# A change to a kernel

A Trainium2 kernel in Tile for eight cores. Each change is traced through the code before it is run; then its result is given, and at the end why.

## The inputs

From the reference program:

~~~python
kernel_name = 'mk_prb_d1_jaxref_r8_148c53'
~~~

The reference program's inputs, by name, type and shape, before any split over the cores:

~~~text
L0_attn_x: bfloat16 [8, 256, 256]
L0_attn_w_qkv: bfloat16 [768, 256]
L0_attn_b_qkv: bfloat16 [768]
L0_attn_w_o: bfloat16 [256, 256]
L0_attn_b_o: bfloat16 [256]
L0_ffn_gate_w: bfloat16 [64, 256]
L0_ffn_w_gate_up: bfloat16 [64, 352, 256]
L0_ffn_w_down: bfloat16 [64, 256, 176]
L0_ffn_ws_gate_up: bfloat16 [704, 256]
L0_ffn_ws_down: bfloat16 [256, 352]
~~~

## The kernel

This version passes the check below.

~~~python
import concourse.bass as bass
from concourse import mybir
BF = mybir.dt.bfloat16
F32 = mybir.dt.float32
ALU = mybir.AluOpType
AF = mybir.ActivationFunctionType
ET = mybir.EngineType
GROUPS = [list(range(8))]
C = 48
NSL = 8 * C
BIG = 3.0e38
def input_shard_spec():
    ax = ("core_a", "core_b", "hbm")
    return {
        "L0_attn_x": (ax, None, None),
    }
def kernel(tc, ins, outs):
    Kern(tc, ins, outs[0]).run()
class Kern:
    def __init__(self, tc, ins, out):
        self.tc, self.nc, self.ins, self.out = tc, tc.nc, ins, out
    def f(self):
        return self.ps.tile([128, 512], F32, name="psb", tag="b")
    three, turn = False, 0
    def lend(self):
        self.turn += 1
        return self.three and self.turn % 3 == 0
    def b(self):
        if self.lend():
            return self.accf.bitcast(BF)
        return self.pt.tile([128, 1024], BF, name="ptb", tag="t")
    def ft(self):
        if self.lend():
            return self.accf
        return self.pt.tile([128, 512], F32, name="ptf", tag="t")
    def warm(self, n):
        for _ in range(n):
            self.nc.tensor.matmul(self.accf, self.ones[:], self.wz[:], start=True, stop=True)
    def cp(self, eng, o, i):
        if eng is self.nc.scalar:
            eng.copy(o, i)
        else:
            eng.tensor_copy(o, i)
    def tile(self, shape, dt, name):
        return self.sb.tile(shape, dt, name=name)
    def loads(self):
        nc, ins, tile = self.nc, self.ins, self.tile
        S, A = nc.sync, nc.scalar
        self.x = tile([128, 2, 256], BF, "x")
        S.dma_start(out=self.x[:], in_=ins["L0_attn_x"].rearrange("o (t p) f -> p (o t) f", p=128))
        self.gw = tile([64, 256], BF, "gw")
        S.dma_start(out=self.gw[:], in_=ins["L0_ffn_gate_w"][:, :])
        self.wqkv = tile([128, 6, 256], BF, "wqkv")
        wq = ins["L0_attn_w_qkv"].rearrange("(t p) f -> p t f", p=128)
        S.dma_start(out=self.wqkv[:], in_=wq)
        bq = ins["L0_attn_b_qkv"]
        self.bqk16 = tile([128, 4], BF, "bqk16")
        A.dma_start(out=self.bqk16[:], in_=bq[0:512].rearrange("(t p) -> p t", p=128))
        self.wgu = ins["L0_ffn_w_gate_up"].rearrange("e (u r) f -> r e u f", u=2)
        self.wd = ins["L0_ffn_w_down"].rearrange("e (p i) f -> p e i f", i=2)
        self.wguA = tile([112, 8, 2, 256], BF, "wguA")
        self.wguB = tile([128, 8, 256], BF, "wguB")
        self.wdn = tile([128, 8, 2, 176], BF, "wdn")
        base = S.partition_id() * 8
        for ep in range(4):
            self.load_pair(base, ep)
            if ep == 0:
                self.bv = tile([128, 256], BF, "bv")
                S.dma_start(out=self.bv[:], in_=bq[512:768].rearrange("(o f) -> o f", o=1).broadcast_to([128, 256]))
            if ep == 1:
                self.wo = tile([128, 2, 256], BF, "wo")
                S.dma_start(out=self.wo[:], in_=ins["L0_attn_w_o"].rearrange("(p i) f -> p i f", i=2))
        self.wsg = tile([128, 6, 256], BF, "wsg")
        wsg = ins["L0_ffn_ws_gate_up"]
        S.dma_start(out=self.wsg[:, 0:5], in_=wsg[0:640].rearrange("(t p) f -> p t f", p=128))
        S.dma_start(out=self.wsg[:, 5], in_=wsg[576:704])
        self.wsd = tile([128, 2, 352], BF, "wsd")
        S.dma_start(out=self.wsd[:], in_=ins["L0_ffn_ws_down"].rearrange("(p i) f -> p i f", i=2))
        self.bo = tile([128, 256], BF, "bo")
        S.dma_start(out=self.bo[:], in_=ins["L0_attn_b_o"].rearrange("(o f) -> o f", o=1).broadcast_to([128, 256]))
    def load_pair(self, base, ep):
        S = self.nc.sync
        e2 = slice(2 * ep, 2 * ep + 2)
        src = bass.ds(base + 2 * ep, 2)
        for u in range(2):
            S.dma_start(out=self.wguA[:, e2, u], in_=self.wgu[0:112, src, u])
        for u in range(2):
            S.dma_start(out=self.wguB[64 * u:64 * u + 64, e2], in_=self.wgu[112:176, src, u])
        S.dma_start(out=self.wdn[:, e2], in_=self.wd[:, src])
    def consts(self):
        nc, tile = self.nc, self.tile
        P, V = nc.gpsimd, nc.vector
        self.ones = tile([128, 128], BF, "ones")
        V.memset(self.ones[:], 1.0)
        scr = tile([128, 2], F32, "scre")
        V.memset(scr[:], 0.0)
        self.nc.scalar.activation(scr[:], scr[:], AF.Exp)
        self.wz = tile([128, 512], BF, "wz")
        V.memset(self.wz[:], 0.0)
        self.mhalf = tile([128, 2], F32, "mhalf")
        V.memset(self.mhalf[:], -0.5)
        self.Lx = tile([128, 2, 66], F32, "Lx")
        V.memset(self.Lx[:, :, 64:66], BIG)
        self.vaug = tile([128, 2, 16, 17], BF, "vaug")
        V.memset(self.vaug[:, :, :, 16:17], 1.0)
        self.ident = tile([128, 128], BF, "ident")
        P.affine_select(out=self.ident[:], in_=self.ones[:], compare_op=ALU.is_equal, fill=0.0, base=0,
                        pattern=[[-1, 128]], channel_multiplier=1)
        self.pidx = tile([128, 2], mybir.dt.int32, "pidx")
        P.iota(self.pidx[:], pattern=[[16, 2]], base=0, channel_multiplier=1)
        self.tri = tile([128, 128], BF, "tri")
        P.affine_select(out=self.tri[:], in_=self.ones[:], compare_op=ALU.is_gt, fill=0.0, base=0,
                        pattern=[[1, 128]], channel_multiplier=-1)
        self.iota = tile([128, 32, 8], BF, "iota")
        P.iota(self.iota[:], pattern=[[1, 32], [0, 8]], base=-64, channel_multiplier=0,
               allow_small_or_imprecise_dtypes=True)
    def consts2(self):
        nc, tile = self.nc, self.tile
        P = nc.gpsimd
        self.thr = tile([128, 3, 64], F32, "thr")
        P.memset(self.thr[:, 0:2], 32.0)
        P.memset(self.thr[:, 2], float(C))
        self.cvi = tile([128, 2], mybir.dt.int32, "cvi")
        P.iota(self.cvi[:], pattern=[[128, 2]], base=0, channel_multiplier=1)
        self.cv = tile([128, 2, 256], BF, "cv")
        P.memset(self.cv[:], -64.0)
        self.at = tile([128, 2, 16, 16], BF, "at")
        P.memset(self.at[:], 0.0)
        self.a1 = [tile([128, C, 8], BF, "a1_%d" % i) for i in range(3)]
        for a1 in self.a1:
            P.memset(a1[0:64], 0.0)
    def parity(self):
        V, tile = self.nc.vector, self.tile
        pm = tile([128, 2], mybir.dt.int32, "pmi")
        V.tensor_scalar(pm[:], self.pidx[:], 16, None, ALU.bitwise_and)
        self.par = tile([128, 2], F32, "par")
        V.tensor_scalar(self.cvi[:], self.cvi[:], 3, None, ALU.arith_shift_right)
        self.cvf = tile([128, 2], F32, "cvf")
        V.tensor_copy(self.cvf[:], self.cvi[:])
        V.tensor_scalar(self.par[:], pm[:], 1.0 / 16.0, None, ALU.mult)
    def logits(self):
        nc, tile = self.nc, self.tile
        V, A, P, T = nc.vector, nc.scalar, nc.gpsimd, nc.tensor
        p1, p2 = self.b(), self.b()
        for h in range(2):
            for t in range(2):
                T.transpose(p1[:, h * 256 + t * 128:h * 256 + t * 128 + 128], self.x[:, t, h * 128:h * 128 + 128],
                            self.ident[:])
        for h in range(2):
            T.transpose(p2[:, h * 64:h * 64 + 64], self.gw[:, h * 128:h * 128 + 128], self.ident[0:64, 0:64])
        xg = tile([128, 512], BF, "xg")
        gwT = tile([128, 2, 64], BF, "gwT")
        A.copy(xg[:], p1[:, 0:512])
        V.tensor_copy(gwT[:].rearrange("p a b -> p (a b)"), p2[:, 0:128])
        gT = [gwT[:, h] for h in range(2)]
        self.pl = pl = self.f()
        self.warm(2)
        for h in range(2):
            T.matmul(pl[:, 128:192], self.ones[:], gT[h], start=(h == 0), stop=(h == 1))
        for t in range(2):
            for h in range(2):
                T.matmul(pl[:, t * 64:t * 64 + 64], xg[:, h * 256 + t * 128:h * 256 + t * 128 + 128], gT[h],
                         start=(h == 0), stop=(h == 1))
    def stats(self):
        nc, tile = self.nc, self.tile
        V, P = nc.vector, nc.gpsimd
        st6 = tile([128, 2, 6], F32, "st6")
        self.mv = mv = tile([128, 2, 2], F32, "mv")
        for t in range(2):
            V.bn_stats(st6[:, t], self.x[:, t])
        for t in range(2):
            V.bn_aggr(mv[:, t], st6[:, t])
        var2 = tile([128, 2], F32, "var2")
        V.tensor_scalar(var2[:], mv[:, :, 1], 1e-5, None, ALU.add)
        self.nm = nm = tile([128, 2], F32, "nm")
        V.tensor_scalar(nm[:], mv[:, :, 0], -1.0, None, ALU.mult)
        self.rstd = rstd = tile([128, 2], F32, "rstd")
        P.tensor_tensor(rstd[:], var2[:], self.mhalf[:], ALU.pow)
    def topk(self):
        nc, tile = self.nc, self.tile
        V, A, pl, nm = nc.vector, nc.scalar, self.pl, self.nm
        sg = tile([128, 64], F32, "sgs")
        V.tensor_copy(sg[:], pl[:, 128:192])
        v8 = tile([128, 2, 8], F32, "v8")
        for t in range(2):
            V.scalar_tensor_tensor(self.Lx[:, t, 0:64], sg[:], nm[:, t:t + 1], pl[:, t * 64:t * 64 + 64], ALU.mult, ALU.add)
        for t in range(2):
            V.max(v8[:, t], self.Lx[:, t, 0:64])
        self.nb = nb = tile([128, 2], F32, "nb")
        V.scalar_tensor_tensor(nb[:], v8[:, :, 0], -1.0, self.rstd[:], ALU.mult, ALU.mult)
        V.memset(v8[:, :, 6:8], BIG)
        rep = tile([128, 2, 66], F32, "rep")
        for t in range(2):
            V.match_replace(rep[:, t], v8[:, t], self.Lx[:, t], -BIG)
        self.M = M = tile([128, 2, 64], BF, "M")
        V.tensor_tensor(M[:], rep[:, :, 0:64], self.Lx[:, :, 0:64], ALU.not_equal)
        self.xn = xn = tile([128, 2, 256], BF, "xn")
        for t in range(2):
            nc.gpsimd.tensor_scalar(xn[:, t], self.x[:, t], nm[:, t:t + 1], self.rstd[:, t:t + 1], ALU.add, ALU.mult)
    def positions(self):
        nc, tile = self.nc, self.tile
        V, T, M = nc.vector, nc.tensor, self.M
        self.pp = pp = self.f()
        self.warm(2)
        T.matmul(pp[:, 0:128], self.tri[:], M[:].rearrange("p t e -> p (t e)"), start=True, stop=True)
        T.matmul(pp[:, 128:256], self.ones[:], M[:].rearrange("p t e -> p (t e)"), start=True, stop=True)
        for t in range(2):
            T.matmul(pp[:, 256:320], self.ones[:], M[:, t], start=(t == 0), stop=(t == 1))
        Mn = tile([128, 64], BF, "Mn")
        V.tensor_scalar(Mn[:], M[:, 1], -1.0, None, ALU.mult)
        self.posm = posm = tile([128, 2, 8, 8], BF, "posm")
        for t in range(2):
            V.scalar_tensor_tensor(posm[:, t].rearrange("p j d -> p d j"),
                                   pp[:, t * 64:t * 64 + 64].rearrange("p (d j) -> p d j", d=8),
                                   (-64.0, 33.0)[t], (M[:, 0], Mn[:])[t].rearrange("p (d j) -> p d j", d=8),
                                   ALU.add, ALU.mult)
        self.S = tile([128, 2, 8, 32, 8], BF, "S")
    def onehot(self, jp):
        js = slice(2 * jp, 2 * jp + 2)
        for t in range(2):
            self.nc.vector.tensor_tensor(self.S[:, t, js], self.posm[:, t, js].unsqueeze(2).broadcast_to([128, 2, 32, 8]),
                                         self.iota[:].unsqueeze(1).broadcast_to([128, 2, 32, 8]), ALU.is_equal)
    def overflow(self):
        V, tile = self.nc.vector, self.tile
        self.over = tile([128, 3, 64], F32, "over")
        V.tensor_tensor(self.over[:], self.pp[:, 128:320].rearrange("p (a b) -> p a b", a=3), self.thr[:], ALU.is_gt)
        self.ovft = tile([128, 1], F32, "ovft")
        self.ovf = self.ovft[:]
    def exps(self):
        A, tile = self.nc.scalar, self.tile
        self.E = tile([128, 2, 64], F32, "E")
        self.Z = tile([128, 2], F32, "Z")
        for t in range(2):
            A.activation(self.E[:, t], self.Lx[:, t, 0:64], AF.Exp, bias=self.nb[:, t:t + 1], scale=self.rstd[:, t:t + 1],
                         accum_out=self.Z[:, t:t + 1])
    def weights(self):
        V, tile = self.nc.vector, self.tile
        over = self.over
        sm = tile([128, 2], F32, "sm")
        self.EM = EM = tile([128, 2, 64], F32, "EM")
        for t in range(2):
            V.scalar_tensor_tensor(EM[:, t], self.E[:, t], 0.0, self.M[:, t], ALU.add, ALU.mult, accum_out=sm[:, t:t + 1])
        V.reduce_max(self.ovf, over[:].rearrange("p a b -> p (a b)"), axis=mybir.AxisListType.X)
        den = tile([128, 2], F32, "den")
        V.scalar_tensor_tensor(den[:], self.Z[:], 1e-20, sm[:], ALU.mult, ALU.add)
        self.rden = tile([128, 2], F32, "rden")
        ok = tile([128, 1], F32, "ok")
        V.tensor_scalar(ok[:], self.ovf, -1.0, 1.0, ALU.mult, ALU.add)
        V.reciprocal(self.rden[:], den[:])
        self.rok = tile([128, 2], F32, "rok")
        V.tensor_scalar(self.rok[:], self.rden[:], ok[:, 0:1], None, ALU.mult)
    def weights_b(self):
        V, tile, EM, rok = self.nc.vector, self.tile, self.EM, self.rok
        self.W = tile([128, 2, 8, 8], BF, "W")
        for t in range(2):
            V.tensor_scalar(self.W[:, t].rearrange("p j d -> p d j"), EM[:, t].rearrange("p (d j) -> p d j", d=8),
                            rok[:, t:t + 1], None, ALU.mult)
    def gather(self, jp, engs, units=(0, 1, 2, 3), warm=0):
        T = self.nc.tensor
        for u in units:
            jj, h = u // 2, u % 2
            j = 2 * jp + jj
            pg = self.f()
            if u == 0:
                self.warm(warm)
            for t in range(2):
                T.matmul(pg[:, t * 128:t * 128 + 256], self.xn[:, t, h * 128:h * 128 + 128],
                         self.S[:, t, j].rearrange("p c d -> p (c d)"), start=(t == 0), stop=(t == 1),
                         skip_group_check=True)
            self.cp(engs[u], self.xs[:, jp, :, h, jj, :].rearrange("p d c -> p c d"),
                    pg[:, 0:NSL].rearrange("p (c d) -> p c d", c=C))
    def send_x(self, jp):
        cc = self.cc
        inc = cc.remote_dma_broadcast_einops(
            self.xr[:, jp].rearrange("p r h j c -> p r (h j c)"), self.xs[:, jp].rearrange("p d h j c -> p d (h j c)"),
            remote_sem=cc.sems[jp], rearrange="R p S f -> S p R f")
        cc.wait_inc(cc.sems[jp], inc, acquire=[self.xr[:, jp]])
    def slots_by_row(self):
        T, V, S = self.nc.tensor, self.nc.vector, self.nc.sync
        p1 = self.b()
        for w, src in enumerate((self.posm, self.W)):
            T.transpose(p1[:, w * 128:w * 128 + 128], src[:].rearrange("p t j d -> p (t j d)"), self.ident[:])
        pw = self.tile([128, 2, 128], BF, "pw")
        V.tensor_copy(pw[:], p1[:, 0:256].rearrange("p (a b) -> p a b", a=2))
        scr = self.dr.tile([8, 16, 256], BF, name="scr")
        S.dma_start(out=scr[:].rearrange("d a f -> a d f"), in_=pw[:].rearrange("p w m -> p (w m)"))
        self.PW = self.tile([128, 2, 8, 2, 128], BF, "PW")
        S.dma_start(out=self.PW[:].rearrange("p t j w m -> p (t j w m)"),
                    in_=scr[:].rearrange("d a f -> d (a f)").unsqueeze(0).broadcast_to([16, 8, 4096]))
    def comb(self, j):
        V, P = self.nc.vector, self.nc.gpsimd
        ge = self.tile([128, 2, 2, 128], BF, "ge%d" % j)
        V.tensor_tensor(ge[:], self.PW[:, :, j, 0].unsqueeze(1).broadcast_to([128, 2, 2, 128]),
                        self.cv[:].rearrange("p k (t m) -> p k t m", t=2), ALU.is_equal)
        P.tensor_tensor(self.G[:, j], ge[:], self.PW[:, :, j, 1].unsqueeze(1).broadcast_to([128, 2, 2, 128]), ALU.mult)
    def scatter(self, j, ts=(0, 1)):
        T = self.nc.tensor
        for t in ts:
            for k in range(2):
                T.matmul(self.acc[:, t].rearrange("p a b -> p (a b)"), self.G[:, j, k, t], self.yr[:, j, t + k],
                         start=False, stop=(j == 7 and k == 1), skip_group_check=True)
    def qkv_w(self, part):
        T, V = self.nc.tensor, self.nc.vector
        if part == 0:
            self.wqkT = self.tile([128, 2, 512], BF, "wqkT")
            self.wvT = self.tile([128, 2, 256], BF, "wvT")
            p1 = self.b()
            for h in range(2):
                for e in range(4):
                    T.transpose(p1[:, h * 512 + e * 128:h * 512 + e * 128 + 128], self.wqkv[:, e, h * 128:h * 128 + 128],
                                self.ident[:])
            self.nc.scalar.copy(self.wqkT[:].rearrange("p a b -> p (a b)"), p1[:])
        else:
            p1 = self.b()
            for h in range(2):
                for e in range(2):
                    T.transpose(p1[:, h * 256 + e * 128:h * 256 + e * 128 + 128],
                                self.wqkv[:, 4 + e, h * 128:h * 128 + 128], self.ident[:])
            self.nc.scalar.copy(self.wvT[:].rearrange("p a b -> p (a b)"), p1[:, 0:512])
    def xn_t(self):
        T, V = self.nc.tensor, self.nc.vector
        p1 = self.b()
        for h in range(2):
            for t in range(2):
                T.transpose(p1[:, h * 256 + t * 128:h * 256 + t * 128 + 128], self.xn[:, t, h * 128:h * 128 + 128],
                            self.ident[:])
        self.xnT = self.tile([128, 2, 256], BF, "xnT")
        self.nc.scalar.copy(self.xnT[:], p1[:, 0:512].rearrange("p (a b) -> p a b", a=2))
    def qk_prep(self):
        V = self.nc.vector
        self.bqk = self.tile([128, 4], F32, "bqk")
        V.tensor_copy(self.bqk[:], self.bqk16[:])
        self.bqm = self.tile([128, 2, 2], F32, "bqm")
        for par in range(2):
            V.tensor_scalar(self.bqm[:, par], self.bqk[:, 0:2], self.par[:, 1 - par:2 - par], None, ALU.mult)
        self.qT = self.tile([128, 2, 2, 256], BF, "qT")
        self.kT = self.tile([128, 2, 256], BF, "kT")
    def qk(self, g, engs):
        T, A, V = self.nc.tensor, self.nc.scalar, self.nc.vector
        pq = self.f()
        for w in range(2):
            c0 = w * 256 + g * 128
            for h in range(2):
                T.matmul(pq[:, w * 256:w * 256 + 256], self.wqkT[:, h, c0:c0 + 128], self.xnT[:, h],
                         start=(h == 0), stop=(h == 1))
        if engs[0] is A:
            A.activation(self.kT[:, g], pq[:, 256:512], AF.Identity, bias=self.bqk[:, 2 + g:3 + g])
        else:
            V.tensor_scalar(self.kT[:, g], pq[:, 256:512], self.bqk[:, 2 + g:3 + g], None, ALU.add)
        for par in range(2):
            if engs[1 + par] is A:
                A.activation(self.qT[:, par, g], pq[:, 0:256], AF.Identity, bias=self.bqm[:, par, g:g + 1],
                             scale=self.par[:, 1 - par:2 - par])
            else:
                V.tensor_scalar(self.qT[:, par, g], pq[:, 0:256], self.bqk[:, g:g + 1], self.par[:, 1 - par:2 - par],
                                ALU.add, ALU.mult)
    def vproj(self):
        T, V = self.nc.tensor, self.nc.vector
        for t in range(2):
            pv = self.f()
            for h in range(2):
                T.matmul(pv[:, 0:256], self.xnT[:, h, t * 128:t * 128 + 128], self.wvT[:, h], start=(h == 0), stop=(h == 1))
            V.tensor_tensor(self.vaug[:, t, :, 0:16], pv[:, 0:256].rearrange("p (g d) -> p g d", d=16),
                            self.bv[:].rearrange("p (g d) -> p g d", d=16), ALU.add)
    def scores(self, g, par, ii):
        T, A = self.nc.tensor, self.nc.scalar
        if g == 0 and par == 0 and ii == 0:
            self.probs = self.tile([128, 16, 2, 256], BF, "probs")
        heads = (2 * ii, 2 * ii + 1)
        sps = [self.f() for _ in heads]
        for k in range(2):
            for i in heads:
                r = slice(32 * i, 32 * i + 32)
                T.matmul(sps[i - 2 * ii][:, k * 256:k * 256 + 256], self.kT[r, g, k * 128:k * 128 + 128],
                         self.qT[r, par, g, :], start=True, stop=True)
        for i in heads:
            A.activation(self.probs[:, 8 * g + 2 * i + par].rearrange("p k q -> p (k q)"), sps[i - 2 * ii][:], AF.Exp,
                         scale=0.25)
    def pv(self, g, warm=0):
        T, V = self.nc.tensor, self.nc.vector
        if g == 0:
            self.good = self.tile([128, 2, 16], mybir.dt.int32, "good")
            self.ngood = self.tile([128, 2], F32, "ngood")
        po = self.f()
        self.warm(warm)
        for q in range(2):
            for i in range(8):
                c0 = q * 136 + i * 17
                for k in range(2):
                    T.matmul(po[:, c0:c0 + 17], self.probs[:, 8 * g + i, k, q * 128:q * 128 + 128],
                             self.vaug[:, k, 8 * g + i], start=(k == 0), stop=(k == 1))
        pov = po[:, 0:272].rearrange("p (q g d) -> p q g d", q=2, d=17)
        z = pov[:, :, :, 16]
        good = self.good[:, :, 8 * g:8 * g + 8]
        lo = self.wk.tile([128, 2, 8], F32, name="lo")
        V.tensor_scalar(lo[:], z, 1e-30, None, ALU.is_ge)
        V.scalar_tensor_tensor(good, z, 1e30, lo[:], ALU.is_le, ALU.mult, accum_out=self.ngood[:, g:g + 1])
        rec = self.wk.tile([128, 2, 8], F32, name="rec")
        V.reciprocal(rec[:], z)
        atr = self.wk.tile([128, 2, 8, 16], BF, name="atr")
        V.tensor_tensor(atr[:], pov[:, :, :, 0:16], rec[:].unsqueeze(3).broadcast_to([128, 2, 8, 16]), ALU.mult)
        V.copy_predicated(self.at[:, :, 8 * g:8 * g + 8], good.unsqueeze(3).broadcast_to([128, 2, 8, 16]), atr[:])
    def flag_a(self):
        V = self.nc.vector
        self.fb8 = self.tile([128, 1], BF, "flagb")
        fs = self.tile([128, 1], F32, "flags")
        V.reduce_sum(fs[:], self.ngood[:], axis=mybir.AxisListType.X)
        V.scalar_tensor_tensor(self.fb8[:], fs[:], 32.0, self.ovf, ALU.is_lt, ALU.max)
    def flag_b(self):
        V, T = self.nc.vector, self.nc.tensor
        pf = self.f()
        T.matmul(pf[:, 0:1], self.ones[:], self.fb8[:], start=True, stop=True)
        self.fi = self.tile([128, 1], mybir.dt.int32, "flagi")
        V.tensor_scalar(self.fi[:], pf[:, 0:1], 1.0, None, ALU.min)
    def flag_c(self):
        self.reg = self.nc.values_load(self.fi[0:1, 0:1], min_val=0, max_val=1)
    def fallback(self):
        tc, nc = self.tc, self.nc
        T, V, A, S = nc.tensor, nc.vector, nc.scalar, nc.sync
        wk, tile = self.fb, self.tile
        ats = tile([128, 2, 16, 16], BF, "ats")
        qs = tile([128, 2, 256], BF, "qs")
        V.tensor_tensor(qs[:], self.qT[:, 0], self.qT[:, 1], ALU.add)
        hi = tile([128, 8], mybir.dt.int32, "hi")
        nc.gpsimd.iota(hi[:], pattern=[[-16, 8]], base=0, channel_multiplier=1)
        hm = tile([128, 8], F32, "hm")
        V.tensor_scalar(hi[:], hi[:], 4, None, ALU.arith_shift_right)
        V.tensor_scalar(hm[:], hi[:], 0.0, None, ALU.is_equal)
        with tc.For_i(0, 2) as g:
            with tc.For_i(0, 8) as h:
                mc = wk.tile([128, 1], F32, name="fmc")
                V.tensor_copy(mc[:], hm[:, bass.ds(h, 1)])
                for q in range(2):
                    qh = wk.tile([128, 128], BF, name="fqh")
                    V.tensor_scalar(qh[:], qs[:, bass.ds(g, 1), q * 128:q * 128 + 128], mc[:, 0:1], None, ALU.mult)
                    ss = self.f()
                    T.matmul(ss[:, 0:256], qh[:], self.kT[:, bass.ds(g, 1), :], start=True, stop=True)
                    mx = wk.tile([128, 1], F32, name="fmx")
                    V.reduce_max(mx[:], ss[:, 0:256], axis=mybir.AxisListType.X)
                    V.tensor_scalar(mx[:], mx[:], -0.25, None, ALU.mult)
                    pr = wk.tile([128, 256], BF, name="fpr")
                    A.activation(pr[:], ss[:, 0:256], AF.Exp, scale=0.25, bias=mx[:, 0:1])
                    pp = self.b()
                    for k in range(2):
                        T.transpose(pp[:, k * 128:k * 128 + 128], pr[:, k * 128:k * 128 + 128], self.ident[:])
                    pT = wk.tile([128, 256], BF, name="fpT")
                    V.tensor_copy(pT[:], pp[:, 0:256])
                    po = self.f()
                    for k in range(2):
                        T.matmul(po[:, 0:17], pT[:, k * 128:k * 128 + 128], self.vaug[:, k, bass.ds(g * 8 + h, 1)],
                                 start=(k == 0), stop=(k == 1))
                    rc = wk.tile([128, 1], F32, name="frc")
                    V.reciprocal(rc[:], po[:, 16:17])
                    V.tensor_scalar(ats[:, q, bass.ds(g * 8 + h, 1)], po[:, 0:16], rc[:, 0:1], None, ALU.mult)
        badm = tile([128, 2, 16], mybir.dt.int32, "badm")
        V.tensor_scalar(badm[:], self.good[:], 0.0, None, ALU.is_equal)
        atz = tile([128, 2, 16, 16], BF, "atz")
        V.memset(atz[:], 0.0)
        V.copy_predicated(atz[:], badm[:].unsqueeze(3).broadcast_to([128, 2, 16, 16]), ats[:])
        atT = tile([128, 2, 256], BF, "fatT")
        p1 = self.b()
        for k in range(2):
            for q in range(2):
                T.transpose(p1[:, k * 256 + q * 128:k * 256 + q * 128 + 128],
                            atz[:, q].rearrange("p g d -> p (g d)")[:, k * 128:k * 128 + 128], self.ident[:])
        V.tensor_copy(atT[:], p1[:, 0:512].rearrange("p (a b) -> p a b", a=2))
        for t in range(2):
            py = self.f()
            for k in range(2):
                T.matmul(py[:, 0:256], atT[:, k, t * 128:t * 128 + 128], self.woT[:, k], start=(k == 0), stop=(k == 1))
            ex = self.extra[:, t].rearrange("p a b -> p (a b)")
            V.tensor_tensor(ex, ex, py[:, 0:256], ALU.add)
        Wd = tile([128, 2, 64], F32, "Wd")
        rd = tile([128, 2], F32, "rd")
        V.tensor_scalar(rd[:], self.rden[:], self.ovf, None, ALU.mult)
        for t in range(2):
            V.tensor_scalar(Wd[:, t], self.EM[:, t], rd[:, t:t + 1], None, ALU.mult)
        with tc.For_i(0, 64) as e:
            wA = wk.tile([112, 2, 256], BF, name="fwA")
            wB = wk.tile([128, 256], BF, name="fwB")
            wD = wk.tile([128, 2, 176], BF, name="fwD")
            for u in range(2):
                S.dma_start(out=wA[:, u], in_=self.wgu[0:112, bass.ds(e, 1), u])
                S.dma_start(out=wB[64 * u:64 * u + 64], in_=self.wgu[112:176, bass.ds(e, 1), u])
            S.dma_start(out=wD[:], in_=self.wd[:, bass.ds(e, 1)])
            gT = wk.tile([128, 2, 352], BF, name="fgT")
            dT = wk.tile([128, 2, 256], BF, name="fdT")
            self.w_trans(wA[:], wB[:], wD[:], gT[:].rearrange("p a b -> p (a b)"), dT[:].rearrange("p a b -> p (a b)"), V, V)
            wc = wk.tile([128, 2, 1], F32, name="fwc")
            V.tensor_copy(wc[:], Wd[:, :, bass.ds(e, 1)])
            pgs = [self.f() for _ in range(3)]
            for m in range(3):
                c0, n = 112 * m, 112 if m < 2 else 128
                for h in range(2):
                    T.matmul(pgs[m][0:n, 0:256], gT[:, h, c0:c0 + n], self.xnT[:, h], start=(h == 0), stop=(h == 1))
            s0 = wk.tile([128, 256], BF, name="fs0")
            s1 = wk.tile([128, 256], BF, name="fs1")
            a0 = wk.tile([128, 256], BF, name="fa0")
            a1 = wk.tile([128, 256], BF, name="fa1")
            A.activation(s0[0:112], pgs[0][0:112, 0:256], AF.Silu)
            A.activation(s1[64:128], pgs[2][0:64, 0:256], AF.Silu)
            V.memset(a1[0:64], 0.0)
            V.tensor_tensor(a0[0:112], s0[0:112], pgs[1][0:112, 0:256], ALU.mult)
            V.tensor_tensor(a1[64:128], s1[64:128], pgs[2][64:128, 0:256], ALU.mult)
            for t in range(2):
                py = self.f()
                T.matmul(py[:, 0:256], a0[0:112, t * 128:t * 128 + 128], dT[0:112, 0], start=True, stop=False)
                T.matmul(py[:, 0:256], a1[:, t * 128:t * 128 + 128], dT[:, 1], start=False, stop=True)
                ex = self.extra[:, t].rearrange("p a b -> p (a b)")
                V.scalar_tensor_tensor(ex, py[:, 0:256], wc[:, t, 0:1], ex, ALU.mult, ALU.add)
    def wo_t(self):
        T, V = self.nc.tensor, self.nc.vector
        self.woT = self.tile([128, 2, 256], BF, "woT")
        p1 = self.b()
        for k in range(2):
            for o in range(2):
                T.transpose(p1[:, k * 256 + o * 128:k * 256 + o * 128 + 128], self.wo[:, o, k * 128:k * 128 + 128], self.ident[:])
        V.tensor_copy(self.woT[:], p1[:, 0:512].rearrange("p (a b) -> p a b", a=2))
    def at_t(self, eng):
        T = self.nc.tensor
        self.atT = self.tile([128, 2, 256], BF, "atT")
        p1 = self.b()
        for k in range(2):
            for q in range(2):
                T.transpose(p1[:, k * 256 + q * 128:k * 256 + q * 128 + 128],
                            self.at[:, q].rearrange("p g d -> p (g d)")[:, k * 128:k * 128 + 128], self.ident[:])
        self.cp(eng, self.atT[:], p1[:, 0:512].rearrange("p (a b) -> p a b", a=2))
    def attn_b(self, k):
        T = self.nc.tensor
        for t in range(2):
            T.matmul(self.acc[:, t].rearrange("p a b -> p (a b)"), self.atT[:, k, t * 128:t * 128 + 128], self.woT[:, k],
                     start=(t == 0 and k == 0), stop=False, skip_group_check=True)
    def w_trans(self, wA, wB, wD, oG, oD, ea, eb, warm=0):
        T = self.nc.tensor
        p1 = self.b()
        self.warm(warm)
        for h in range(2):
            for u in range(2):
                T.transpose(p1[:, h * 352 + u * 112:h * 352 + u * 112 + 112], wA[:, u, h * 128:h * 128 + 128],
                            self.ident[0:112, 0:112])
            T.transpose(p1[:, h * 352 + 224:h * 352 + 352], wB[:, h * 128:h * 128 + 128], self.ident[:])
        self.cp(ea, oG, p1[:, 0:704])
        p1 = self.b()
        for k in range(2):
            for i in range(2):
                T.transpose(p1[:, k * 256 + i * 128:k * 256 + i * 128 + 128], wD[:, i, 48 * k:48 * k + 128], self.ident[:])
        self.cp(eb, oD, p1[:, 0:512])
    def exp_w(self, e, ea, eb, warm=0):
        self.w_trans(self.wguA[:, e], self.wguB[:, e], self.wdn[:, e], self.wguT[:, e].rearrange("p a b -> p (a b)"),
                     self.wdT[:, e].rearrange("p a b -> p (a b)"), ea, eb, warm)
    def shared_w(self, h, eng, eng2=None):
        T, V = self.nc.tensor, self.nc.vector
        if h == 0:
            self.wsgT = self.tile([128, 2, 704], BF, "wsgT")
            self.wsdT = self.tile([128, 3, 256], BF, "wsdT")
        p1 = self.b()
        if h < 2:
            for e in range(6):
                c0 = 128 * e if e < 5 else 576
                T.transpose(p1[:, c0:c0 + 128], self.wsg[:, e, h * 128:h * 128 + 128], self.ident[:])
            self.cp(eng, self.wsgT[:, h], p1[:, 0:704])
        else:
            for m in range(3):
                n = 128 if m < 2 else 96
                for i in range(2):
                    T.transpose(p1[0:n, m * 256 + i * 128:m * 256 + i * 128 + 128], self.wsd[:, i, m * 128:m * 128 + n],
                                self.ident[:])
            self.cp(eng, self.wsdT[:, 0:2], p1[:, 0:512].rearrange("p (a b) -> p a b", a=2))
            self.cp(eng2, self.wsdT[0:96, 2], p1[0:96, 512:768])
    def shared(self, m):
        T, V, A = self.nc.tensor, self.nc.vector, self.nc.scalar
        if m == 0:
            self.acts = self.tile([128, 3, 256], BF, "acts")
        n = 128 if m < 2 else 96
        pm = self.f()
        for u in range(2):
            for h in range(2):
                c0 = u * 352 + m * 128
                T.matmul(pm[0:n, u * 256:u * 256 + 256], self.wsgT[:, h, c0:c0 + n], self.xnT[:, h],
                         start=(h == 0), stop=(h == 1))
        sil = self.wk.tile([128, NSL], BF, name="sil")
        A.activation(sil[0:n, 0:256], pm[0:n, 0:256], AF.Silu)
        V.tensor_tensor(self.acts[0:n, m], sil[0:n, 0:256], pm[0:n, 256:512], ALU.mult)
    def shared_b(self, t):
        T, acts = self.nc.tensor, self.acts
        for m in range(3):
            n = 128 if m < 2 else 96
            T.matmul(self.acc[:, t].rearrange("p a b -> p (a b)"), acts[0:n, m, t * 128:t * 128 + 128], self.wsdT[0:n, m],
                     start=False, stop=False, skip_group_check=True)
    def expert(self, j, order=(0, 2, 1)):
        T, V, A = self.nc.tensor, self.nc.vector, self.nc.scalar
        jp, jj = j // 2, j % 2
        pgs = [self.f() for _ in range(3)]
        for m in order:
            c0, n = 112 * m, 112 if m < 2 else 128
            for h in range(2):
                T.matmul(pgs[m][0:n, 0:NSL], self.wguT[:, j, h, c0:c0 + n], self.xr[:, jp, :, h, jj, :],
                         start=(h == 0), stop=(h == 1))
        wk = self.wk
        s0 = wk.tile([128, NSL], BF, name="sil")
        s1 = wk.tile([128, NSL], BF, name="sil1")
        a0 = wk.tile([128, C, 8], BF, name="a0")
        a1 = self.a1[j % 3]
        A.activation(s0[0:112], pgs[0][0:112, 0:NSL], AF.Silu)
        A.activation(s1[64:128], pgs[2][0:64, 0:NSL], AF.Silu)
        return s0, s1, a0, a1, pgs
    def act(self, st):
        V = self.nc.vector
        s0, s1, a0, a1, pgs = st
        V.tensor_tensor(a0[0:112], s0[0:112].rearrange("p (r c) -> p c r", r=8),
                        pgs[1][0:112, 0:NSL].rearrange("p (r c) -> p c r", r=8), ALU.mult)
        V.tensor_tensor(a1[64:128], s1[64:128].rearrange("p (r c) -> p c r", r=8),
                        pgs[2][64:128, 0:NSL].rearrange("p (r c) -> p c r", r=8), ALU.mult)
        return a0, a1
    def down(self, j, a, engs=None, pool=None):
        cc = self.cc
        T, V, A = self.nc.tensor, self.nc.vector, self.nc.scalar
        a0f = a[0][:].rearrange("p c r -> p (c r)")
        a1f = a[1][:].rearrange("p c r -> p (c r)")
        engs = engs or (A, V)
        for k0, n, eng in ((0, 2, engs[0]), (2, 1, engs[1])):
            py = (pool or self.f)()
            for k in range(k0, k0 + n):
                o = py[:, (k - k0) * 256:(k - k0) * 256 + 256]
                T.matmul(o, a0f[0:112, k * 128:k * 128 + 128], self.wdT[0:112, j, 0], start=True, stop=False)
                T.matmul(o, a1f[:, k * 128:k * 128 + 128], self.wdT[:, j, 1], start=False, stop=True)
            self.cp(eng, self.ys[:, j, k0:k0 + n].rearrange("p a b -> p (a b)"), py[:, 0:n * 256])
        inc = cc.remote_dma_broadcast_einops(
            self.yr[:, j].rearrange("p k h -> p (k h)"), self.ys[:, j].rearrange("p k h -> p (k h)"),
            remote_sem=cc.sems[4 + j], rearrange="R (c S) f -> S (c R) f", sizes={"c": 16})
        cc.wait_inc(cc.sems[4 + j], inc, acquire=[self.yr[:, j]])
    def slot_ids(self):
        for k in range(2):
            self.nc.gpsimd.tensor_scalar(self.cv[:, k], self.cv[:, k], self.cvf[:, k:k + 1], None, ALU.add)
    def extra_init(self):
        for t in range(2):
            self.nc.gpsimd.tensor_tensor(self.extra[:, t], self.x[:, t].rearrange("p (q i) -> p i q", i=2),
                                         self.bo[:].rearrange("p (q i) -> p i q", i=2), ALU.add)
    def run(self):
        from contextlib import ExitStack
        tc, nc, tile = self.tc, self.nc, self.tile
        V, A, P, T = nc.vector, nc.scalar, nc.gpsimd, nc.tensor
        PS = bass.MemoryType.PSUM
        order = {ET.PE, ET.DVE, ET.Activation, ET.Pool}
        with ExitStack() as st:
            self.sb = st.enter_context(tc.tile_pool(name="sb", bufs=1))
            self.wk = st.enter_context(tc.tile_pool(name="wk", bufs=3))
            self.fb = st.enter_context(tc.tile_pool(name="fb", bufs=1))
            self.dr = st.enter_context(tc.tile_pool(name="dr", bufs=1, space=bass.MemoryType.DRAM))
            self.pt = st.enter_context(tc.tile_pool(name="pt", bufs=2, space=PS))
            self.xs = tile([128, 4, 8, 2, 2, C], BF, "xs")
            self.xr = tile([128, 4, 8, 2, 2, C], BF, "xr")
            self.ys = tile([128, 8, 3, 256], BF, "ys")
            self.yr = tile([128, 8, 3, 256], BF, "yr")
            fin = [tile([128, 256], BF, "fin%d" % t) for t in range(2)]
            every = [tile([128, 8, 256], BF, "every%d" % t) for t in range(2)]
            self.wguT = tile([128, 8, 2, 352], BF, "wguT")
            self.wdT = tile([128, 8, 2, 256], BF, "wdT")
            self.G = tile([128, 8, 2, 2, 128], BF, "G")
            self.extra = tile([128, 2, 2, 128], F32, "extra")
            self.cc = cc = st.enter_context(tc.collective(
                replica_groups=GROUPS, sems=14, shared_outs=[self.xr[:], self.yr[:], every[0][:], every[1][:]]))
            self.ps = st.enter_context(tc.tile_pool(name="ps", bufs=5, space=PS))
            self.pa = st.enter_context(tc.tile_pool(name="pa", bufs=1, space=PS))
            self.acc = self.pa.tile([128, 2, 2, 128], F32, name="acc")
            self.accf = self.acc[:].rearrange("p a b c -> p (a b c)")
            with tc.manual_schedule(engines=order):
                self.loads()
                self.consts()
                self.stats()
                self.warm(4)
                self.logits()
                self.topk()
                self.qkv_w(0)
                self.xn_t()
                self.consts2()
                self.parity()
                self.qk_prep()
                self.qkv_w(1)
                self.exps()
                self.positions()
                self.qk(0, (A, A, A))
                self.onehot(0)
                self.exp_w(0, V, V)
                self.gather(0, (V, A, V, A), warm=1)
                self.send_x(0)
                self.onehot(1)
                self.qk(1, (A, A, A))
                self.overflow()
                self.gather(1, (V, A, V, A))
                self.send_x(1)
                self.exp_w(1, V, A)
                self.vproj()
                e0 = self.expert(0)
                self.onehot(2)
                a0 = self.act(e0)
                e1 = self.expert(1)
                self.exp_w(2, V, V)
                a1 = self.act(e1)
                self.down(0, a0)
                self.gather(2, (V, A, V, A))
                self.send_x(2)
                e2 = self.expert(2)
                self.onehot(3)
                a2 = self.act(e2)
                self.down(1, a1)
                self.exp_w(3, V, A)
                self.gather(3, (V, A, V, A))
                self.send_x(3)
                e3 = self.expert(3)
                self.scores(0, 0, 0)
                self.weights()
                a3 = self.act(e3)
                self.scores(0, 0, 1)
                self.three = True
                self.down(2, a2, (V, V), self.ft)
                self.weights_b()
                self.scores(0, 1, 0)
                self.exp_w(4, V, V)
                self.scores(0, 1, 1)
                self.slots_by_row()
                self.down(3, a3, (V, V), self.ft)
                self.scores(1, 0, 0)
                self.slot_ids()
                self.extra_init()
                self.exp_w(5, V, V)
                self.scores(1, 0, 1)
                self.exp_w(6, V, V)
                self.scores(1, 1, 0)
                self.wo_t()
                self.pv(0)
                self.scores(1, 1, 1)
                self.exp_w(7, V, V)
                e4 = self.expert(4, (0, 1, 2))
                self.pv(1)
                e5 = self.expert(5, (0, 1, 2))
                self.shared_w(0, A)
                a4 = self.act(e4)
                self.at_t(V)
                self.shared_w(1, A)
                self.three = False
                self.down(4, a4, None, self.ft)
                self.attn_b(0)
                self.attn_b(1)
                a5 = self.act(e5)
                self.comb(0)
                e6 = self.expert(6, (0, 1, 2))
                self.shared_w(2, A, A)
                self.comb(1)
                self.down(5, a5, None, self.ft)
                self.comb(2)
                self.scatter(0)
                a6 = self.act(e6)
                self.flag_a()
                e7 = self.expert(7, (0, 1, 2))
                self.scatter(1)
                self.comb(3)
                self.comb(4)
                self.down(6, a6, None, self.ft)
                a7 = self.act(e7)
                self.shared(0)
                self.scatter(2)
                self.comb(5)
                self.shared(1)
                self.down(7, a7, (A, V), self.ft)
                self.comb(6)
                self.comb(7)
                self.flag_b()
                self.scatter(3)
                self.shared(2)
                self.scatter(4)
                self.flag_c()
            with tc.If(self.reg > 0):
                self.fallback()
            with tc.manual_schedule(engines=order):
                o = self.out.rearrange("b (t p) f -> t p b f", p=128)
                for t in range(2):
                    for j in (5, 6):
                        self.scatter(j, (t,))
                    self.shared_b(t)
                    self.scatter(7, (t,))
                    V.tensor_tensor(fin[t][:].rearrange("p (q i) -> p i q", i=2), self.acc[:, t], self.extra[:, t], ALU.add)
                    inc = cc.remote_dma_broadcast_einops(every[t][:], fin[t][:], remote_sem=cc.sems[12 + t],
                                                         repeat="R p f -> S p R f")
                    cc.wait_inc(cc.sems[12 + t], inc, acquire=[every[t][:]])
                    nc.sync.dma_start(out=o[t], in_=every[t][:])
~~~

## The check

Each version is built for the chip and then run in the instruction-level simulator with its race detector on. The run must end, and the outputs must be finite and agree with the reference within bounds. A version can fail by a data race, a semaphore race, a deadlock, NaN or inf, wrong values, a read of memory that it has not written, or a refusal by the build. The simulator fills memory that was never written with NaN and refuses most reads of bytes that still belong to an earlier tile. Tile gives a tile its slot at its first write; tiles of one tag take their slots in the order in which the code first writes them, while other ready work may be reordered; a deadlock over slots is found when the kernel is built. The race detector takes semaphore waits and drains, with what follows from them, as order. Queue order serves between TensorE's matmuls and transposes, except in the row-tile case below; on another engine it does not order a compute instruction's write after an earlier compute instruction's read, whatever the distance. It also counts as data races, when nothing orders them, two engines on one PSUM bank and 32-partition quadrant, reads included; two matmuls from different row tiles of one tiling mode into one bank and quadrant; and two Pool instructions in which different Q7 cores both read or both write the same 16 partitions, the cores being counted from each operand's start partition. A wait on an engine's compute instruction covers its earlier compute instructions. Most reads of SBUF or PSUM bytes last written under another tensor's name are refused, padding included.

## Change 1, to the kernel above

~~~diff
--- before.py
+++ after.py
@@ -1,5 +1,6 @@
 import concourse.bass as bass
 from concourse import mybir
+from concourse.libnrt import PhysicalAddress, get_dma_mask_from_physical, logical_to_physical_core_id
 BF = mybir.dt.bfloat16
 F32 = mybir.dt.float32
 ALU = mybir.AluOpType
@@ -632,6 +633,16 @@
     def slot_ids(self):
         for k in range(2):
             self.nc.gpsimd.tensor_scalar(self.cv[:, k], self.cv[:, k], self.cvf[:, k:k + 1], None, ALU.add)
+    def to_rank0(self, dst, src, sem):
+        cc = self.cc
+        for arm in self.tc.SwitchCoreId([ET.Pool]):
+            me = arm.logical % 8
+            chip = [logical_to_physical_core_id(arm.logical - me + r, arm.node_id_4) for r in range(8)]
+            to = PhysicalAddress.from_phys(chip[0], node_id=arm.node_id_4)
+            cc.remote_dma(dst[:, me], src, remote_sem=sem, pid=to.pnc, routing_id=to.rid,
+                          dma_engine_mask=get_dma_mask_from_physical(chip[me], chip[0]))
+            if me == 0:
+                cc.wait_inc(sem, sum(get_dma_mask_from_physical(c, chip[0]).bit_count() for c in chip), acquire=[dst])
     def extra_init(self):
         for t in range(2):
             self.nc.gpsimd.tensor_tensor(self.extra[:, t], self.x[:, t].rearrange("p (q i) -> p i q", i=2),
@@ -709,11 +720,11 @@
                 self.send_x(3)
                 e3 = self.expert(3)
                 self.scores(0, 0, 0)
-                self.weights()
                 a3 = self.act(e3)
-                self.scores(0, 0, 1)
                 self.three = True
                 self.down(2, a2, (V, V), self.ft)
+                self.scores(0, 0, 1)
+                self.weights()
                 self.weights_b()
                 self.scores(0, 1, 0)
                 self.exp_w(4, V, V)
@@ -728,11 +739,11 @@
                 self.exp_w(6, V, V)
                 self.scores(1, 1, 0)
                 self.wo_t()
+                self.scores(1, 1, 1)
                 self.pv(0)
-                self.scores(1, 1, 1)
-                self.exp_w(7, V, V)
                 e4 = self.expert(4, (0, 1, 2))
                 self.pv(1)
+                self.exp_w(7, V, V)
                 e5 = self.expert(5, (0, 1, 2))
                 self.shared_w(0, A)
                 a4 = self.act(e4)
@@ -780,7 +791,5 @@
                     self.shared_b(t)
                     self.scatter(7, (t,))
                     V.tensor_tensor(fin[t][:].rearrange("p (q i) -> p i q", i=2), self.acc[:, t], self.extra[:, t], ALU.add)
-                    inc = cc.remote_dma_broadcast_einops(every[t][:], fin[t][:], remote_sem=cc.sems[12 + t],
-                                                         repeat="R p f -> S p R f")
-                    cc.wait_inc(cc.sems[12 + t], inc, acquire=[every[t][:]])
+                    self.to_rank0(every[t][:], fin[t][:], cc.sems[12 + t])
                     nc.sync.dma_start(out=o[t], in_=every[t][:])
~~~

### Trace

1. The hunks in order.
 - Import: three names from `concourse.libnrt`.
 - New method `to_rank0(dst, src, sem)`: one `cc.remote_dma` per core and a wait on one core; touches `dst`, `src` and `sem`.
 - `run`, first move: `weights()` and `scores(0, 0, 1)` now come after `self.three = True` and `down(2, ...)`. Touches PSUM tags "b" and "t", the lent `accf`, and the tiles `EM`, `ovf`, `rden`, `rok`.
 - `run`, second move: `scores(1, 1, 1)` goes before `pv(0)`, and `exp_w(7)` goes after `pv(1)`. Touches tags "b" and "t", `probs`, `wguT[:, 7]`, `wdT[:, 7]`.
 - Tail: the broadcast of `fin[t]` into `every[t]` and its wait become `self.to_rank0(every[t][:], fin[t][:], cc.sems[12 + t])`. The DMA to `o[t]` stays.

2. First move, PSUM tag "b" with 5 slots. Could the order close a cycle? `expert(3)` takes three tiles and `scores(0, 0, 0)` two, five in all. `pgs[0]` is released by its Silu, `pgs[1]` and `pgs[2]` by `act(e3)`, and the two score tiles by their Exp. `down(2, a2, (V, V), self.ft)` takes tag "t" or `accf`, never "b". When `scores(0, 0, 1)` needs two slots, `act(e3)` and the earlier Exps are already ahead of it in program order on VectorE and ScalarE. None of them needs a later TensorE result, so no cycle forms.

3. First move, data. Does anything read what `weights` writes before its new place? `weights_b` reads `EM` and `rok` and stands directly after it. `ovf` is next read by `flag_a`, and `rden` only by `fallback`. Inputs `E`, `Z`, `M` and `over` come from `exps`, `topk` and `overflow`, all earlier. `scores(0, 0, 1)` writes heads 4 and 6 of `probs`, read first by `pv(0)`. This closes on `self.weights_b()` following `self.weights()`.

4. The lending counter. Does moving calls change which tile gets `accf`? Only `b` and `ft` raise `turn`. `scores`, `weights`, `pv` and `expert` call neither, so moving them leaves the sequence intact: `down(2)` 2, `exp_w(4)` 2, `slots_by_row` 1, `down(3)` 2, `exp_w(5)` 2, `exp_w(6)` 2, `wo_t` 1, `exp_w(7)` 2, `shared_w(0)` 1, `at_t` 1, `shared_w(1)` 1. The same calls are lent. All lent uses precede `self.three = False`, and `attn_b(0)` starts the accumulation with `start=(t == 0 and k == 0)` after that.

5. Second move, slots. `scores(1, 1, 0)` and `scores(1, 1, 1)` take four "b" tiles, `pv(0)` the fifth. `expert(4)` takes three, freed from score tiles by Exp on ScalarE; those Exps depend only on the earlier score matmuls. `pv(1)` takes one and `expert(5)` three. After the Silus of e4, its `pgs[1]` and `pgs[2]` remain until `act(e4)`: 2 + 3 = 5, provided the tile of `pv(1)` is free. It is freed by VectorE work in `pv(1)`, which precedes the copies of `exp_w(7, V, V)`. Those copies wait on transposes that need weights and a "t" slot or the lent `accf`, so no instruction waits on a later one.

6. Second move, bank sharing. Score matmuls use `r = slice(32 * i, 32 * i + 32)`, so the two heads lie in different row tiles. The Trainium skill's PSUM page says different row tiles may not write one bank at the same time. Each head has its own tile in `sps`, and two live tiles do not share a bank. A recycled bank passes through the Exp that read it, whose wait orders the next writer. Closed by `sps = [self.f() for _ in heads]`.

7. `exp_w(7)` moved later: its outputs `wguT[:, 7]` and `wdT[:, 7]` are first read by `expert(7)` and `down(7)`, far below `expert(5)`. `pv(0)` reads heads 0 to 7, all written by the g = 0 scores; `pv(1)` reads 8 to 15, and `scores(1, 1, 1)` still stands before it. `good` and `ngood` are still created by `pv(0)` first. Closed.

8. `to_rank0` shapes. `dst` is [128, 8, 256], so `dst[:, me]` is [128, 256], matching `src`. With `me = 0` the block is column 0, with `me = 3` column 3, with `me = 7` column 7; the eight are disjoint and fill `every[t]` on rank 0. `pid=to.pnc` and `routing_id=to.rid` always come from `chip[0]`, so every arm targets rank 0. Operands are SBUF on both sides, which a DMA may use. The signature of `remote_dma` and the contents of the imported module are not printed.

9. Semaphore count. Rank 0 waits for `sum(get_dma_mask_from_physical(c, chip[0]).bit_count() for c in chip)`. Each sender uses the mask of its own pair `(chip[me], chip[0])`, so if each engine in the mask raises the semaphore by one, the sum is the total of all eight. A partial set of increments cannot meet it. Semaphores 12 and 13 serve one t each, with no reuse. What one remote DMA adds is not printed; nothing here shows a mismatch.

10. Who writes `every[t]` on ranks 1 to 7? Previously the broadcast form, with `repeat="R p f -> S p R f"`, filled it on every core, and every core waited with `acquire=[every[t][:]]`. Now in arm `me = 1` the only access is `cc.remote_dma(dst[:, me], ...)` to rank 0; the same for `me = 4` and `me = 7`. `if me == 0:` leaves the other arms with no wait and no acquire. A search of the other code for `every`: it is created in `run`, listed in `shared_outs`, and nowhere memset or written locally. So on seven cores none of its 8 x 256 elements per partition receives data.

11. Does anything read it there? `nc.sync.dma_start(out=o[t], in_=every[t][:])` follows the call at the loop level, outside `if me == 0:` and outside the arms. All eight cores execute it, for t = 0 and t = 1. On ranks 1 to 7 it reads all of `every[t]`, never written, which the simulator holds as NaN, and copies it to that core's output. On rank 0 the read comes after the acquire and is sound.

12. Can an earlier tile have left valid bytes in that place? `every` comes from pool `sb` with `bufs=1` under its own name, so nothing fills it first; old bytes under another name would be refused as well. Whether the outputs of ranks 1 to 7 are compared is not shown, but the check names the read itself as a failure.

13. Weighing. The schedule moves close on slots and data, and the semaphore total is consistent. The certain fault is the unconditional output DMA on seven cores from a never-written `every[t]`, met at t = 0 on any schedule. It should be reported as a read of unwritten memory, with NaN in the output as the second form. The version would survive only if such a plain copy is tolerated and rank 0's output alone is compared. The forecast is a failure by the unwritten read.

Verdict before the run: it reads memory that it has not written, or goes out of bounds (chance of passing: 30 in 100).

### Result

The version read memory that it had not written, or went out of bounds.

~~~text
concourse.bass_interp.WorkerFailure: Worker process crashed during simulation: 2 (exit code 1), 3 (exit code 1), 4 (exit code 1), 5 (exit code 1), 6 (exit code 1), 7 (exit code 1), 8 (exit code 1)
Worker 2 raised RuntimeError: Attempt to read data for sbuf tensor every0_114 (id: 12) accessed memory that's uninitialized
(The other workers' errors are in this exception's `raised`, and on stderr.)
~~~

## Trying a fix

Steps 10 and 11 found it: `every0_114` is `every[0]`, read by the output DMA. The failed workers 2 to 8, counted from 1, are likely ranks 1 to 7. The repair must confine both output DMAs, `every[1]`'s included, to the arm of rank 0.

~~~diff
--- before.py
+++ after.py
@@ -634,5 +634,5 @@
         for k in range(2):
             self.nc.gpsimd.tensor_scalar(self.cv[:, k], self.cv[:, k], self.cvf[:, k:k + 1], None, ALU.add)
-    def to_rank0(self, dst, src, sem):
+    def to_rank0(self, dst, src, sem, out):
         cc = self.cc
         for arm in self.tc.SwitchCoreId([ET.Pool]):
@@ -644,4 +644,5 @@
             if me == 0:
                 cc.wait_inc(sem, sum(get_dma_mask_from_physical(c, chip[0]).bit_count() for c in chip), acquire=[dst])
+                self.nc.gpsimd.dma_start(out=out, in_=dst)
     def extra_init(self):
         for t in range(2):
@@ -792,4 +793,3 @@
                     self.scatter(7, (t,))
                     V.tensor_tensor(fin[t][:].rearrange("p (q i) -> p i q", i=2), self.acc[:, t], self.extra[:, t], ALU.add)
-                    self.to_rank0(every[t][:], fin[t][:], cc.sems[12 + t])
-                    nc.sync.dma_start(out=o[t], in_=every[t][:])
+                    self.to_rank0(every[t][:], fin[t][:], cc.sems[12 + t], o[t])
~~~

Ranks 1 to 7 no longer read `every[t]`. On rank 0 the DMA, issued on the switched engine Pool, waits for its arm's announced count. No peer needs rank 0's second send to finish its first, so this wait closes no cycle. Risks are a comparison of outputs on the other ranks, now unwritten, a wrong semaphore total, and a refusal of the DMA inside the arm. The balance favours a pass. Chance of passing: 66 in 100.

The patched version passed the check.

The pass confirms that the seven other cores no longer read `every[t]`, and that their unwritten outputs do not fail the check; it was not run on a chip. The patch cures the fault. On rank 0 Pool now waits for the first tile's arrivals before its second send. "Must confine" is too strong: any fix that gives those cores defined bytes before the read would serve.

## Why change 1 failed

The deciding rule comes from the check: SBUF memory that was never written may as a rule not be read by an output DMA. In the passing kernel the broadcast with `repeat="R p f -> S p R f"` and its acquire on every core protected the output DMA.

On a chip the failing version would store leftover SBUF bytes into seven cores' outputs. Whether anything uses those outputs is not printed, and it was not run.

The trace in hindsight. The forecast was right. Steps 10 and 11 decided it.

Step 11's "copies it to that core's output" describes what the code asks for, but not the run: the simulator raised the error at the read, so worker 2, whose text is printed, stopped there before any copy. Step 9's "Rank 0 waits for" is loosely worded: `cc.wait_inc` only declares the count, and the later DMA reading `dst` waits for it.

Step 12's doubt is settled in part: the read itself is refused, and the patched version passes although seven cores write no output. Steps 8 and 9 rested on an unprinted `remote_dma` and import; the patched version's pass, with the send, the mask and the count unchanged, shows no fault there in the simulator.

To carry over. When a broadcast to all cores becomes a send to one core, check every later read of the receiving buffer on the other cores, especially one left outside the receiver's branch.
